# Cross-engine ordering around the per-pair q/k restacking, and column indexing of the token-shift buffer, in a fused attention and gated-FFN kernel in raw Bass

A Trainium2 kernel in raw Bass, reviewed for correctness before it was run.

## The reference

~~~python
import numpy as np
import jax
import jax.numpy as jnp
def _softmax(x, axis=-1):
    return jax.nn.softmax(x, axis=axis)
def _gelu(x):
    return jax.nn.gelu(x, approximate=True)
def _silu(x):
    return jax.nn.silu(x)
def _sigmoid(x):
    return jax.nn.sigmoid(x)
def _layernorm(x, axis=-1, eps=1e-05):
    m = jnp.mean(x, axis=axis, keepdims=True)
    v = jnp.var(x, axis=axis, keepdims=True)
    return (x - m) / jnp.sqrt(v + eps)
def _scatter_add(tgt, idx, src, axis=0):
    return tgt.at[idx].add(src)
def _segment_sum(src, seg, n):
    return jax.ops.segment_sum(src, seg, n)
kernel_name = 'mk_seq_postln_d1_jaxref_r8_f908d2'
def setup_inputs(seed: int=0):
    np.random.seed(seed)
    _w = jnp.asarray
    def _L0_attn_setup():
        import jax, jax.numpy as jnp
        import numpy as np
        B, S, H, N, D = (2, 256, 128, 16, 64)
        PAD = -30000.0
        key = jax.random.key(seed)
        kx, kqkv, kout, krpe = jax.random.split(key, 4)
        x = jax.random.normal(kx, (B, S, H), jnp.float32)
        qkv = jax.random.normal(kqkv, (H, 3, N, D), jnp.float32) * H ** (-0.5)
        out_w = jax.random.normal(kout, (N, D, H), jnp.float32) * (N * D) ** (-0.5)
        rpe_bias = jax.random.normal(krpe, (N, S), jnp.float32) * 0.02
        return {'x': x, 'qkv': qkv, 'out_w': out_w, 'rpe_bias': rpe_bias}
    _L0_attn_in = _L0_attn_setup()
    def _L0_ffn_setup():
        import jax, jax.numpy as jnp
        import numpy as np
        DIM = 128
        def _reference_tuple_inner(x, W_r, W_k, W_v, mu_r, mu_k):
            B, T, C = x.shape
            x_prev = jnp.concatenate([jnp.zeros((B, 1, C), x.dtype), x[:, :-1, :]], axis=1)
            xr = mu_r * x + (1.0 - mu_r) * x_prev
            xk = mu_k * x + (1.0 - mu_k) * x_prev
            r = jax.nn.sigmoid(jnp.einsum('btc,dc->btd', xr, W_r))
            k = jnp.einsum('btc,dc->btd', xk, W_k)
            k_act = jnp.square(jax.nn.relu(k))
            out = r * jnp.einsum('btc,dc->btd', k_act, W_v)
            new_state = x[:, -1, :]
            return (out, new_state)
        key = jax.random.key(seed)
        ks = jax.random.split(key, 6)
        B, T, C = (8, 256, DIM)
        x = jax.random.normal(ks[0], (B, T, C), dtype=jnp.float32)
        s = 1.0 / np.sqrt(C)
        W_r = jax.random.uniform(ks[1], (C, C), jnp.float32, -s, s)
        W_k = jax.random.uniform(ks[2], (C, C), jnp.float32, -s, s)
        W_v = jax.random.uniform(ks[3], (C, C), jnp.float32, -s, s)
        mu_r = jax.random.uniform(ks[4], (C,), jnp.float32)
        mu_k = jax.random.uniform(ks[5], (C,), jnp.float32)
        return {'x': x, 'W_r': W_r, 'W_k': W_k, 'W_v': W_v, 'mu_r': mu_r, 'mu_k': mu_k}
    _L0_ffn_in = _L0_ffn_setup()
    _d = {'L0_attn_x': _L0_attn_in['x'], 'L0_attn_qkv': _L0_attn_in['qkv'], 'L0_attn_out_w': _L0_attn_in['out_w'], 'L0_attn_rpe_bias': _L0_attn_in['rpe_bias'], 'L0_ffn_W_r': _L0_ffn_in['W_r'], 'L0_ffn_W_k': _L0_ffn_in['W_k'], 'L0_ffn_W_v': _L0_ffn_in['W_v'], 'L0_ffn_mu_r': _L0_ffn_in['mu_r'], 'L0_ffn_mu_k': _L0_ffn_in['mu_k']}
    _x0 = _d['L0_attn_x']
    _d['L0_attn_x'] = jax.random.normal(jax.random.fold_in(jax.random.key(seed), 1), (4, 1024, 128), dtype=_x0.dtype)
    del _x0
    return _d
def reference(L0_attn_x, L0_attn_qkv, L0_attn_out_w, L0_attn_rpe_bias, L0_ffn_W_r, L0_ffn_W_k, L0_ffn_W_v, L0_ffn_mu_r, L0_ffn_mu_k):
    def _L0_attn_ref(x, qkv, out_w, rpe_bias):
        import jax, jax.numpy as jnp
        import numpy as np
        B, S, H, N, D = (2, 256, 128, 16, 64)
        PAD = -30000.0
        q, k, v = jnp.einsum('bsx,xMnd->Mbnsd', x, qkv)
        s = x.shape[1]
        a = jnp.einsum('bnsd,bntd->bnst', q, k) * q.shape[-1] ** (-0.5)
        cum = jnp.cumsum(rpe_bias[:, :s], axis=-1)
        rel = jnp.arange(s)[:, None] - jnp.arange(s)[None, :]
        bias = jnp.where(rel >= 0, cum[:, jnp.clip(rel, 0)], PAD)
        a = jax.nn.softmax(a + bias, axis=-1)
        mix = jnp.einsum('bnst,bntd->bnsd', a, v)
        return jnp.einsum('bnsd,ndx->bsx', mix, out_w)
    def _L0_ffn_ref(x, W_r, W_k, W_v, mu_r, mu_k):
        import jax, jax.numpy as jnp
        import numpy as np
        DIM = 128
        def _reference_tuple_inner(x, W_r, W_k, W_v, mu_r, mu_k):
            B, T, C = x.shape
            x_prev = jnp.concatenate([jnp.zeros((B, 1, C), x.dtype), x[:, :-1, :]], axis=1)
            xr = mu_r * x + (1.0 - mu_r) * x_prev
            xk = mu_k * x + (1.0 - mu_k) * x_prev
            r = jax.nn.sigmoid(jnp.einsum('btc,dc->btd', xr, W_r))
            k = jnp.einsum('btc,dc->btd', xk, W_k)
            k_act = jnp.square(jax.nn.relu(k))
            out = r * jnp.einsum('btc,dc->btd', k_act, W_v)
            new_state = x[:, -1, :]
            return (out, new_state)
        return _reference_tuple_inner(x, W_r, W_k, W_v, mu_r, mu_k)[0]
    x = L0_attn_x
    x = _layernorm(x + _L0_attn_ref(x, L0_attn_qkv, L0_attn_out_w, L0_attn_rpe_bias), axis=-1)
    x = _layernorm(x + _L0_ffn_ref(x, L0_ffn_W_r, L0_ffn_W_k, L0_ffn_W_v, L0_ffn_mu_r, L0_ffn_mu_k), axis=-1)
    return x
_drawn_inputs = setup_inputs
def setup_inputs(seed=0):
    import zlib
    import numpy as np
    out = dict(_drawn_inputs(seed))
    spreads = {}
    factors = {'L0_attn_rpe_bias': 6.542, 'L0_ffn_W_r': 3.161, 'L0_ffn_mu_r': 6.247}
    for name, (base, spread) in spreads.items():
        noise = np.random.default_rng([zlib.crc32(name.encode()), seed]).standard_normal(out[name].shape)
        drawn = base * np.exp(spread * noise) if base else spread * noise
        out[name] = jnp.asarray(drawn.astype(out[name].dtype))
    for name, factor in factors.items():
        out[name] = (out[name] * factor).astype(out[name].dtype)
    return out
~~~

## The kernel before

This version failed with a data race:

~~~text
RaceCondition: Single-core race (core 0)
WRITE(q_hi) without proper synchronization with prior op READ(q_hi) that updates stacked1 to 112, but this WRITE only waited on stacked1 >= 96. The prior op is SDMA packets on HWDGE queue of SP (qSPDynamicHW) engines 0,1,2,3,4,5,6,7,8,9,10,11,12,13,14,15 (#39 on engine 0).
Prior Instruction I-110 :  SP DMACopy wait:S[scored]>=16 out=[dt.float32@q_st1_set:[[1024, 64], [1, 1024]]] in=[dt.float32@q_hi_set+65536:[[1024, 64], [1, 1024]]] queue=qSPDynamicHW mode=Copy oob_is_err=True cce_op=AluOpType.bypass single_packet=False ant_dge_precooked=False  update:S[stacked1]+=16
Current Instruction I-664 : ACT Activation wait:S[projected]>=R[Activation_tmp_661] out=[dt.float32r@q_hi_set:[[1024, 128], [1, 512]]] in=[dt.float32@ps_m_set:[[512, 128], [1, 512]], 0, -0.125, 0] func=ActivationFunctionType.Copy  update:S[hi_ready]++1
~~~

~~~python
import concourse.bass as bass
from concourse import mybir
from contextlib import ExitStack
F32 = mybir.dt.float32
F32R = mybir.dt.float32r
ALU = mybir.AluOpType
ACT = mybir.ActivationFunctionType
BATCH, SEQ, C = 4, 1024, 128
HEADS, D, SPAN = 16, 64, 256
P = 128
PAIRS = HEADS // 2
PAIR_STEPS = BATCH * PAIRS
TILES = SEQ // P
GROUP = 4
NEAR = SPAN + P
FAR = SEQ - NEAR
MASKED = 30000.0
EPS = 1e-5
SCALE = -(D ** -0.5)
ROWS = [(h, i) for g in range(TILES // GROUP) for h in range(2) for i in range(GROUP * g, GROUP * g + GROUP)]
NROWS = len(ROWS)
LEAD = 3
PSLOTS = 4
def bank_list():
    out = []
    for r, (_, i) in enumerate(ROWS):
        for b0 in range(0, i + 1, 4):
            out.append((r, b0, min(4, i + 1 - b0)))
    return out
BANKS = bank_list()
NBANKS = len(BANKS)
PROJ_SLOTS = (0, 2, 4, 6, 8, 10)
NPROJ = len(PROJ_SLOTS)
EP1, EP2, EP3, EP4 = 3, 5, 7, 9
MIX_FAR = 0
MIX_NEAR = 10
TILE_LAG = PAIRS + 1
CH = 13
def build(nc, x, qkv, out_w, rpe, w_r, w_k, w_v, mu_r, mu_k, out):
    seq_d = nc.dram_tensor("bias_by_distance", (HEADS, P, 4 * P), F32, kind="Internal").ap()
    toeplitz = bass.AP(seq_d.tensor, P - 1, [[P * 4 * P, HEADS], [4 * P - 1, P], [1, NEAR]])
    mix_d = nc.dram_tensor("mix_transposed", (PAIR_STEPS, P, SEQ), F32, kind="Internal").ap()
    xt_d = nc.dram_tensor("x_transposed", (BATCH, P, SEQ), F32, kind="Internal").ap()
    x_tiles = x.rearrange("b (t p) c -> p (b t) c", p=P)
    x_rows = x.rearrange("b s c -> (b s) c")
    out_rows = out.rearrange("b s c -> (b s) c")
    qkv_pairs = qkv.rearrange("c m (r h) d -> r c m (h d)", h=2)
    wo_pairs = out_w.rearrange("(r h) d c -> (h d) r c", h=2)
    with ExitStack() as ctx:
        def sb(name, shape, dt=F32):
            return ctx.enter_context(nc.sbuf_tensor(name, shape, dt))
        def ps(name, shape):
            return ctx.enter_context(nc.psum_tensor(name, shape, F32))
        def sem(name):
            return ctx.enter_context(nc.semaphore(name))
        ident = sb("ident", [P, P])
        wo = sb("wo", [P, PAIRS, C])
        w_t = sb("w_t", [P, 3, C])
        mu = sb("mu", [P, 4])
        eps = sb("eps", [P, 1])
        x_cur = sb("x_cur", [P, SEQ])
        w_cur = sb("w_cur", [P, 3, P])
        q_hi, q_lo, k_hi, k_lo = (sb(n, [P, SEQ], F32R) for n in ("q_hi", "q_lo", "k_hi", "k_lo"))
        v_new = sb("v_new", [P, TILES, P])
        q_st = [sb(f"q_st{h}", [P, SEQ], F32R) for h in range(2)]
        kh_st = [sb(f"kh_st{h}", [P, SEQ], F32R) for h in range(2)]
        kl_st = [sb(f"kl_st{h}", [P, SEQ], F32R) for h in range(2)]
        v_cur = sb("v_cur", [P, TILES, P])
        table = sb("table", [P, 2, SEQ])
        prob = sb("prob", [P, PSLOTS, SEQ])
        low = sb("low", [P, NROWS])
        total = sb("total", [P, NROWS])
        inv = sb("inv", [P, NROWS])
        pt = [[sb(f"pt{h}{g}", [P, GROUP * (g + 1), GROUP * P]) for g in range(2)] for h in range(2)]
        mix_sb = [sb(f"mix_sb{g}", [P, GROUP * P]) for g in range(2)]
        x_t = sb("x_t", [P, BATCH * SEQ])
        mix_tile = sb("mix_tile", [P, PAIRS, P])
        x_res = sb("x_res", [P, C])
        y1 = sb("y1", [P, C])
        x1 = sb("x1", [P, C])
        x1_t = sb("x1_t", [P, 1 + SEQ])
        shift = sb("shift", [P, 2, P])
        xr_t = sb("xr_t", [P, P])
        xk_t = sb("xk_t", [P, P])
        gate1, k_act, y2, o_tile = xr_t, xk_t, y1, x_res
        y3, gate = shift[:, 0, :], shift[:, 1, :]
        stats = sb("stats", [P, 2, 6])
        mv = sb("mv", [P, 2, 2])
        lnv = sb("lnv", [P, 2])
        rstd = sb("rstd", [P, 2])
        x_in = prob[:, :, :].rearrange("p a (t c) -> p (a t) c", c=C)
        rpe_in = pt[0][0][0:HEADS, 0, 0:SPAN]
        rpe_t = pt[0][0][:, 1, 0:2 * HEADS].rearrange("p (a n) -> p a n", a=2)
        upper = pt[1][0][:, 0:2, :]
        w_raw = pt[1][1][:, 0, 0:3 * C].rearrange("p (a c) -> p a c", a=3)
        seq_sb = pt[0][0][0:HEADS, 2, :]
        ps_s = [ps(f"ps_s{k}", [P, SEQ]) for k in range(2)]
        ps_t = [ps(f"ps_t{k}", [P, 4 * P]) for k in range(2)]
        ps_o = ps("ps_o", [P, GROUP * P])
        ps_m = ps("ps_m", [P, 4 * P])
        s_in_x, s_in_w, s_in_rpe, s_in_mu = sem("in_x"), sem("in_w"), sem("in_rpe"), sem("in_mu")
        s_const = sem("const")
        s_zero = sem("zero")
        s_setup_t = sem("setup_transposed")
        s_xt = sem("xt_copied")
        s_wt = sem("wt_copied")
        s_rpe_t = sem("rpe_t")
        s_seq_mm = sem("seq_matmul")
        s_seq = sem("seq_ready")
        s_seq_dram = sem("seq_in_dram")
        s_xt_dram = sem("xt_in_dram")
        s_mu = sem("mu_ready")
        s_load = sem("pair_loaded")
        s_proj = sem("projected")
        s_hi = sem("hi_ready")
        s_lo = sem("lo_ready")
        s_v = sem("v_ready")
        s_stack = [sem(f"stacked{h}") for h in range(2)]
        s_table = [sem(f"table{h}") for h in range(2)]
        s_vcur = sem("v_cur_loaded")
        s_score = sem("scored")
        s_biased = sem("biased")
        s_exp = sem("exped")
        s_inv = sem("inverted")
        s_norm = sem("normalised")
        s_tr = sem("transposed")
        s_ev = [sem("evacuated_dve"), sem("evacuated_act")]
        s_pv = sem("mixed")
        s_o = sem("mix_evacuated")
        s_mix_d = [sem(f"mix_in_dram{g}") for g in range(2)]
        s_xres, s_mixt = sem("x_res_loaded"), sem("mix_tile_loaded")
        s_e1, s_e4, s_e6, s_e8 = sem("out_projected"), sem("x1_transposed"), sem("rk_projected"), sem("v_projected")
        s_chain = sem("tile_chain")
        s_ln = sem("log_var")
        s_rstd = sem("rstd_ready")
        s_x1t = sem("x1_t_ready")
        s_sig = sem("exp_gate")
        s_store = sem("stored")
        s_own = sem("own_instruction")
        def lone(e):
            e.sem_inc(s_own, 1)
        def drive(e, step, tile):
            step(0, prev=False, tile_too=False, more=True)
            with e.Fori(1, TILE_LAG) as n:
                step(n, prev=True, tile_too=False, more=True)
            with e.Fori(TILE_LAG, PAIR_STEPS - 1) as n:
                step(n, prev=True, tile_too=True, more=True)
            step(PAIR_STEPS - 1, prev=True, tile_too=True, more=False)
            step(PAIR_STEPS, prev=True, tile_too=False, more=None)
            with e.Fori(PAIR_STEPS, PAIR_STEPS + TILE_LAG) as n:
                tile(n)
        def rows_ahead(n, more, slot):
            if slot + LEAD < NROWS:
                return [(n, slot + LEAD)]
            return [(n + 1, slot + LEAD - NROWS)] if more else []
        block = ctx.enter_context(nc.Block())
        @block.sync
        def _(sp):
            sp.dma_start(x_in[:, 0:TILES, :], x_tiles[:, 0:TILES, :]).then_inc(s_in_x, 16)
            sp.dma_start(rpe_in, rpe).then_inc(s_in_rpe, 16)
            sp.dma_start(w_cur[:, :, :], qkv_pairs[0, :, :, :]).then_inc(s_load, 16)
            sp.dma_start(x_in[:, TILES:, :], x_tiles[:, TILES:, :]).then_inc(s_in_x, 16)
            for n, w in enumerate((w_r, w_k, w_v)):
                sp.dma_start(w_raw[:, n, :], w).then_inc(s_in_w, 16)
            sp.dma_start(wo[:, :, :], wo_pairs).then_inc(s_in_w, 16)
            for n, m in enumerate((mu_r, mu_k)):
                sp.dma_start(mu[:, n:n + 1], m.rearrange("(c a) -> c a", a=1)).then_inc(s_in_mu, 16)
            sp.wait_ge(s_xt, 1)
            sp.dma_start(x_cur[:, :], x_t[:, 0:SEQ]).then_inc(s_load, 16)
            sp.wait_ge(s_seq, 2)
            copies = seq_sb.unsqueeze(1).broadcast_to([HEADS, P, 4 * P])
            sp.dma_start(seq_d[0:2, :, :], copies[0:2, :, :]).then_inc(s_seq_dram, 16)
            sp.wait_ge(s_seq_dram, 16)
            sp.wait_ge(s_zero, 1)
            for h in range(2):
                sp.dma_start(table[:, h, FAR:], toeplitz[h, :, :]).then_inc(s_table[h], 16)
            sp.dma_start(seq_d[2:, :, :], copies[2:, :, :]).then_inc(s_seq_dram, 16)
            def stack(h):
                own = slice(D * h, D * h + D)
                for dst, top, bottom in ((q_st[h], q_hi, q_lo), (kh_st[h], k_hi, k_hi), (kl_st[h], k_lo, k_lo)):
                    sp.dma_start(dst[0:D, :].bitcast(F32), top[own, :].bitcast(F32)).then_inc(s_stack[h], 16)
                    sp.dma_start(dst[D:P, :].bitcast(F32), bottom[own, :].bitcast(F32)).then_inc(s_stack[h], 16)
            sp.wait_ge(s_lo, 4)
            stack(0)
            stack(1)
            sp.wait_ge(s_v, 2)
            sp.dma_start(v_cur[:, :, :], v_new[:, :, :]).then_inc(s_vcur, 16)
            sp.wait_ge(s_xt, BATCH)
            sp.dma_start(xt_d.rearrange("b c s -> c b s"), x_t.rearrange("p (b s) -> p b s", b=BATCH)).then_inc(s_xt_dram, 16)
            sp.wait_ge(s_seq_dram, 32)
            sp.wait_ge(s_xt_dram, 16)
            def loads(m):
                sp.wait_ge(s_proj, NPROJ * m)
                lone(sp)
                sp.dma_start(w_cur[:, :, :], qkv_pairs[bass.ds(m % PAIRS, 1), :, :, :]).then_inc(s_load, 16)
                sp.dma_start(x_cur[:, :], xt_d[bass.ds(m // PAIRS % BATCH, 1), :, :]).then_inc(s_load, 16)
            def store_mix(n, g):
                sp.wait_ge(s_o, 2 * n + g + 2)
                lone(sp)
                sp.dma_start(mix_d[bass.ds(n, 1), :, GROUP * P * g:GROUP * P * (g + 1)], mix_sb[g][:, :])\
                    .then_inc(s_mix_d[g], 16)
            def tile_loads(n, tail=False):
                sp.wait_ge(s_store, 16 * (n - TILE_LAG) + 16)
                lone(sp)
                sp.dma_start(x_res[:, :], x_rows[bass.ds((n - TILE_LAG) * P, P), :]).then_inc(s_xres, 16)
                for g in range(2):
                    sp.wait_ge(s_mix_d[g], 16 * PAIR_STEPS + 16 if tail else 16 * n)
                    lone(sp)
                tiles = mix_d.rearrange("(b r) d (t s) -> b t d r s", r=PAIRS, s=P)
                e = n - TILE_LAG
                sp.dma_start(mix_tile[:, :, :], tiles[bass.ds(e // TILES, 1), bass.ds(e % TILES, 1), :, :, :])\
                    .then_inc(s_mixt, 16)
            def tile_store(n):
                sp.wait_ge(s_chain, CH * (n - TILE_LAG) + 2 * CH)
                lone(sp)
                sp.dma_start(out_rows[bass.ds((n - TILE_LAG) * P, P), :], o_tile[:, :]).then_inc(s_store, 16)
            def restack(n, h):
                rows = NROWS - GROUP * (1 - h)
                sp.wait_ge(s_score, NROWS * n + rows)
                stack(h)
                sp.wait_ge(s_biased, NROWS * n + rows + 2)
                lone(sp)
                sp.dma_start(table[:, h, FAR:],
                             toeplitz[bass.ds((n + 1) % PAIRS * 2 + h, 1), :, :]).then_inc(s_table[h], 16)
            loads(1)
            def step(n, prev, tile_too, more):
                if tile_too:
                    tile_loads(n)
                if prev and more is not None:
                    sp.wait_ge(s_v, 2 * n + 2)
                    sp.wait_ge(s_pv, 2 * n + 2)
                    sp.dma_start(v_cur[:, :, :], v_new[:, :, :]).then_inc(s_vcur, 16)
                if more:
                    sp.wait_ge(s_lo, 4 * n + 8)
                    restack(n, 0)
                if prev:
                    store_mix(n - 1, 1)
                if tile_too:
                    tile_store(n)
                if more:
                    loads(n + 2)
                    restack(n, 1)
                if more is not None:
                    store_mix(n, 0)
            def tile(n):
                tile_loads(n, tail=True)
                tile_store(n)
            drive(sp, step, tile)
            sp.wait_ge(s_store, 16 * BATCH * TILES + 16)
        @block.gpsimd
        def _(pool):
            pool.memset(ident[:, :], 0.0).then_inc(s_const, 1)
            pool.wait_ge(s_const, 1)
            pool.affine_select(out=ident[:, :], in_=ident[:, :], compare_op=ALU.not_equal, fill=1.0, base=0,
                               pattern=[[-1, P]], channel_multiplier=1).then_inc(s_const, 1)
            pool.memset(upper, 1.0).then_inc(s_const, 1)
            pool.wait_ge(s_const, 3)
            pool.affine_select(out=upper, in_=upper, compare_op=ALU.is_gt, fill=0.0, base=-(NEAR - 1),
                               pattern=[[P, 2], [1, 4 * P]], channel_multiplier=1).then_inc(s_const, 1)
            pool.memset(table[:, :, 0:FAR], 0.0).then_inc(s_zero, 1)
            pool.memset(x1_t[:, 0:1], 0.0).then_inc(s_zero, 1)
            pool.memset(eps[:, :], EPS).then_inc(s_zero, 1)
            def normalise(n, r):
                width = P * (ROWS[r][1] + 1)
                pool.wait_ge(s_inv, NROWS * n + r + 1)
                row = prob[:, r % PSLOTS, 0:width]
                nc.gpsimd.tensor_tensor(row, row, inv[:, r:r + 1].broadcast_to([P, width]), ALU.mult)\
                    .then_inc(s_norm, 1)
            with pool.Fori(0, PAIR_STEPS) as n:
                for r in range(NROWS):
                    normalise(n, r)
        @block.scalar
        def _(act):
            nc.scalar.preload_act_table_set("natural_log_exp_and_others")
            for g in range(BATCH):
                act.wait_ge(s_setup_t, g + 1)
                nc.scalar.activation(x_t[:, SEQ * g:SEQ * g + SEQ], ps_s[g % 2][:, :], ACT.Copy).then_inc(s_xt, 1)
            def project(m, c):
                act.wait_ge(s_proj, NPROJ * m + c + 1)
                if c < 4:
                    dst, scale = (q_hi, SCALE) if c < 2 else (k_hi, 1.0)
                    half = slice(512 * (c % 2), 512 * (c % 2) + 512)
                    nc.scalar.activation(dst[:, half], ps_m[:, :], ACT.Copy, scale=scale).then_inc(s_hi, 1)
                else:
                    half = slice(4 * (c - 4), 4 * (c - 4) + 4)
                    if c == 4 and not (isinstance(m, int) and m == 0):
                        act.wait_ge(s_vcur, 16 * m)
                    nc.scalar.activation(v_new[:, half, :], ps_m[:, :].rearrange("p (t d) -> p t d", d=P),
                                         ACT.Copy).then_inc(s_v, 1)
            def exps(n, r):
                width = P * (ROWS[r][1] + 1)
                act.wait_ge(s_biased, NROWS * n + r + 3)
                row = prob[:, r % PSLOTS, 0:width]
                nc.scalar.activation(row, row, ACT.Exp, bias=low[:, r:r + 1], scale=-1.0,
                                     accum_out=total[:, r:r + 1]).then_inc(s_exp, 1)
            def evacuate(n, k):
                r, b0, nb = BANKS[k]
                h, i = ROWS[r]
                g = i // GROUP
                act.wait_ge(s_pv, 2 * n + g + 1)
                act.wait_ge(s_tr, NBANKS * (n + 1) + k + 1)
                nc.scalar.activation(pt[h][g][:, b0:b0 + nb, P * (i % GROUP):P * (i % GROUP) + P],
                                     ps_t[1][:, 0:nb * P].rearrange("p (b s) -> p b s", s=P),
                                     ACT.Copy).then_inc(s_ev[1], 1)
            def tile_step(n, slot):
                e = n - TILE_LAG
                for which, at in ((0, EP1 + 1), (1, EP4 + 1)):
                    if slot == at:
                        act.wait_ge(s_chain, CH * (e + 1) + (3 if which == 0 else 12))
                        nc.scalar.activation(lnv[:, which:which + 1], mv[:, which, 1:2], ACT.Ln,
                                             bias=eps[:, 0:1]).then_inc(s_ln, 1)
                        act.wait_ge(s_ln, 2 * e + which + 1)
                        nc.scalar.activation(rstd[:, which:which + 1], lnv[:, which:which + 1], ACT.Exp,
                                             scale=-0.5).then_inc(s_rstd, 1)
                if slot == EP2:
                    act.wait_ge(s_e4, e + 1)
                    lone(act)
                    nc.scalar.activation(x1_t[:, bass.ds(1 + n % TILES * P, P)], ps_m[:, 0:P], ACT.Copy)\
                        .then_inc(s_x1t, 1)
                if slot == EP3:
                    act.wait_ge(s_e6, e + 1)
                    nc.scalar.activation(gate, ps_m[:, 0:P], ACT.Exp, scale=-1.0)
                    nc.scalar.activation(k_act[:, :], ps_m[:, P:2 * P], ACT.Relu).then_inc(s_sig, 1)
            for c in range(NPROJ):
                project(0, c)
            act.wait_ge(s_zero, 3)
            for r in range(LEAD):
                exps(0, r)
            def step(n, prev, tile_too, more):
                if more is None:
                    return
                for slot in range(NROWS):
                    if more and slot in PROJ_SLOTS:
                        project(n + 1, PROJ_SLOTS.index(slot))
                    for row in rows_ahead(n, more, slot):
                        exps(*row)
                    for k in range(1, NBANKS, 2):
                        if BANKS[k][0] == slot:
                            evacuate(n, k)
                    if tile_too:
                        tile_step(n, slot)
            def tile(n):
                for slot in range(NROWS):
                    tile_step(n, slot)
            drive(act, step, tile)
        @block.vector
        def _(dve):
            dve.sem_inc(s_biased, 2)
            dve.sem_inc(s_ev[0], 1)
            dve.sem_inc(s_ev[1], 1)
            dve.sem_inc(s_o, 1)
            dve.sem_inc(s_chain, CH)
            dve.sem_inc(s_store, 16)
            dve.sem_inc(s_mix_d[0], 16)
            dve.sem_inc(s_mix_d[1], 16)
            dve.wait_ge(s_in_mu, 32)
            nc.vector.tensor_scalar(mu[:, 2:4], mu[:, 0:2], -1.0, 1.0, ALU.mult, ALU.add).then_inc(s_mu, 1)
            nc.vector.memset(seq_sb[:, NEAR:], MASKED).then_inc(s_seq, 1)
            dve.wait_ge(s_rpe_t, 1)
            nc.vector.tensor_copy(rpe_t, ps_t[0][:, 0:2 * HEADS].rearrange("p (a n) -> p a n", a=2)).then_inc(s_rpe_t, 1)
            dve.wait_ge(s_seq_mm, 1)
            nc.vector.tensor_copy(seq_sb[:, 0:NEAR], ps_t[1][0:HEADS, 0:NEAR]).then_inc(s_seq, 1)
            dve.wait_ge(s_wt, 1)
            nc.vector.tensor_copy(w_t[:, :, :], ps_o[:, 0:3 * P].rearrange("p (a n) -> p a n", a=3)).then_inc(s_wt, 1)
            def project(m, c):
                dve.wait_ge(s_hi, 4 * m + c + 1)
                hi, lo, scale = (q_hi, q_lo, SCALE) if c < 2 else (k_hi, k_lo, 1.0)
                half = slice(512 * (c % 2), 512 * (c % 2) + 512)
                nc.vector.scalar_tensor_tensor(out=lo[:, half], in0=ps_m[:, :], scalar=scale,
                                               in1=hi[:, half].bitcast(F32), op0=ALU.mult, op1=ALU.subtract)\
                    .then_inc(s_lo, 1)
            def bias(n, r):
                h, i = ROWS[r]
                width = P * (i + 1)
                if i % GROUP == 0:
                    dve.wait_ge(s_table[h], 16 * n + 16)
                before = (r - PSLOTS) % NROWS
                dve.wait_ge(s_tr, NBANKS * (n if before > r else n + 1) + sum(b[0] <= before for b in BANKS))
                dve.wait_ge(s_score, NROWS * n + r + 1)
                lone(dve)
                nc.vector.tensor_tensor_reduce(prob[:, r % PSLOTS, 0:width], ps_s[r % 2][:, 0:width],
                                               table[:, h, SEQ - width:], 1.0, 3.0e38, ALU.add, ALU.min,
                                               low[:, r:r + 1]).then_inc(s_biased, 1)
            def invert(n, r):
                dve.wait_ge(s_exp, NROWS * n + r + 1)
                nc.vector.reciprocal(inv[:, r:r + 1], total[:, r:r + 1]).then_inc(s_inv, 1)
            def evacuate(n, k):
                r, b0, nb = BANKS[k]
                h, i = ROWS[r]
                g = i // GROUP
                dve.wait_ge(s_pv, 2 * n + g + 1)
                dve.wait_ge(s_tr, NBANKS * (n + 1) + k + 1)
                nc.vector.tensor_copy(pt[h][g][:, b0:b0 + nb, P * (i % GROUP):P * (i % GROUP) + P],
                                      ps_t[0][:, 0:nb * P].rearrange("p (b s) -> p b s", s=P)).then_inc(s_ev[0], 1)
            def store_mix(n, g):
                dve.wait_ge(s_pv, 2 * n + g + 3)
                dve.wait_ge(s_mix_d[g], 16 * n + 16)
                nc.vector.tensor_copy(mix_sb[g][:, :], ps_o[:, :]).then_inc(s_o, 1)
            def tile_step(n, slot):
                e = n - TILE_LAG
                def link(ins, k):
                    ins.then_inc(s_chain, 1)
                    dve.wait_ge(s_chain, CH * (e + 1) + k)
                if slot == EP1:
                    dve.wait_ge(s_e1, e + 1)
                    dve.wait_ge(s_xres, 16 * e + 16)
                    link(nc.vector.tensor_tensor(y1[:, :], ps_m[:, 0:C], x_res[:, :], ALU.add), 1)
                    link(nc.vector.bn_stats(stats[:, 0, :], y1[:, :]), 2)
                    lone(dve)
                    nc.vector.bn_aggr(mv[:, 0, :], stats[:, 0, :]).then_inc(s_chain, 1)
                if slot == EP1 + 1:
                    dve.wait_ge(s_rstd, 2 * e + 1)
                    nc.vector.tensor_scalar(x1[:, :], y1[:, :], mv[:, 0, 0:1], rstd[:, 0:1],
                                            ALU.subtract, ALU.mult).then_inc(s_chain, 1)
                if slot == EP2 + 1:
                    dve.wait_ge(s_x1t, e + 1)
                    for a, dst in enumerate((xr_t, xk_t)):
                        ins = nc.vector.tensor_scalar(shift[:, a, :], x1_t[:, bass.ds(n % TILES * P, P)],
                                                      mu[:, 2 + a:3 + a], None, ALU.mult)
                        if a == 1:
                            link(ins, 5)
                    for a, dst in enumerate((xr_t, xk_t)):
                        ins = nc.vector.scalar_tensor_tensor(out=dst[:, :], in0=x1_t[:, bass.ds(1 + n % TILES * P, P)],
                                                             scalar=mu[:, a:a + 1], in1=shift[:, a, :],
                                                             op0=ALU.mult, op1=ALU.add)
                    ins.then_inc(s_chain, 1)
                if slot == EP3 + 1:
                    dve.wait_ge(s_sig, e + 1)
                    nc.vector.tensor_tensor(k_act[:, :], k_act[:, :], k_act[:, :], ALU.mult)
                    link(nc.vector.tensor_scalar(gate1[:, :], gate, 1.0, None, ALU.add), 7)
                if slot == EP4:
                    link(nc.vector.reciprocal(gate, gate1[:, :]), 8)
                    dve.wait_ge(s_e8, e + 1)
                    link(nc.vector.tensor_tensor(y2[:, :], ps_m[:, 0:C], gate, ALU.mult), 9)
                    link(nc.vector.tensor_tensor(y3, y2[:, :], x1[:, :], ALU.add), 10)
                    link(nc.vector.bn_stats(stats[:, 1, :], y3), 11)
                    lone(dve)
                    nc.vector.bn_aggr(mv[:, 1, :], stats[:, 1, :]).then_inc(s_chain, 1)
                if slot == EP4 + 1:
                    dve.wait_ge(s_rstd, 2 * e + 2)
                    nc.vector.tensor_scalar(o_tile[:, :], y3, mv[:, 1, 0:1], rstd[:, 1:2],
                                            ALU.subtract, ALU.mult).then_inc(s_chain, 1)
            for c in range(4):
                project(0, c)
            for r in range(LEAD):
                bias(0, r)
                if r:
                    invert(0, r - 1)
            def step(n, prev, tile_too, more):
                if more is None:
                    store_mix(n - 1, 1)
                    return
                for slot in range(NROWS):
                    if more and slot in PROJ_SLOTS[:4]:
                        project(n + 1, PROJ_SLOTS.index(slot))
                    for row in rows_ahead(n, more, slot):
                        bias(*row)
                    for row in rows_ahead(n, more, slot - 1):
                        invert(*row)
                    if prev and slot == MIX_FAR + TILES:
                        store_mix(n - 1, 1)
                    if slot == MIX_NEAR + GROUP:
                        store_mix(n, 0)
                    for k in range(0, NBANKS, 2):
                        if BANKS[k][0] == slot:
                            evacuate(n, k)
                    if tile_too:
                        tile_step(n, slot)
            def tile(n):
                for slot in range(NROWS):
                    tile_step(n, slot)
            drive(dve, step, tile)
        @block.tensor
        def _(pe):
            pe.wait_ge(s_const, 2)
            pe.wait_ge(s_in_rpe, 16)
            for a in range(2):
                ins = nc.tensor.transpose(ps_t[0][:, HEADS * a:HEADS * a + HEADS],
                                          pt[0][0][0:HEADS, 0, P * a:P * a + P], ident[0:HEADS, 0:HEADS])
            ins.then_inc(s_rpe_t, 1)
            for g in range(BATCH):
                pe.wait_ge(s_in_x, 16 if g == 0 else 32)
                if g >= 2:
                    pe.wait_ge(s_xt, g - 1)
                for t in range(TILES):
                    ins = nc.tensor.transpose(ps_s[g % 2][:, P * t:P * t + P], x_in[:, TILES * g + t, :], ident[:, :])
                ins.then_inc(s_setup_t, 1)
            pe.wait_ge(s_rpe_t, 2)
            pe.wait_ge(s_const, 4)
            for a in range(2):
                ins = nc.tensor.matmul(ps_t[1][0:HEADS, :], rpe_t[:, a, :], upper[:, a, :], start=(a == 0), stop=(a == 1))
            ins.then_inc(s_seq_mm, 1)
            pe.wait_ge(s_in_w, 64)
            for a in range(3):
                ins = nc.tensor.transpose(ps_o[:, P * a:P * a + P], w_raw[:, a, :], ident[:, :])
            ins.then_inc(s_wt, 1)
            def project(m, c, tile_too):
                if c == 0:
                    pe.wait_ge(s_load, 32 * m + 32)
                    if not (isinstance(m, int) and m == 0):
                        pe.wait_ge(s_v, 2 * m)
                elif c < 5:
                    pe.wait_ge(s_lo, 4 * m + c)
                else:
                    pe.wait_ge(s_v, 2 * m + 1)
                if tile_too:
                    e = m - 1 - TILE_LAG
                    if c == 2:
                        pe.wait_ge(s_chain, CH * (e + 1) + 1)
                    if c == 3:
                        pe.wait_ge(s_x1t, e + 1)
                    if c == 4:
                        pe.wait_ge(s_sig, e + 1)
                    if c == 5:
                        pe.wait_ge(s_chain, CH * (e + 1) + 9)
                if c < 4:
                    ins = nc.tensor.matmul(ps_m[:, :], w_cur[:, c // 2, :], x_cur[:, 512 * (c % 2):512 * (c % 2) + 512],
                                           start=True, stop=True)
                else:
                    for t in range(4):
                        at = P * (4 * (c - 4) + t)
                        ins = nc.tensor.matmul(ps_m[:, P * t:P * t + P], x_cur[:, at:at + P], w_cur[:, 2, :],
                                               start=True, stop=True)
                ins.then_inc(s_proj, 1)
            def score(n, r):
                h, i = ROWS[r]
                if i % GROUP == 0:
                    pe.wait_ge(s_stack[h], 96 * n + 96)
                pe.wait_ge(s_biased, NROWS * n + r + 1)
                for c0 in range(0, P * (i + 1), 512):
                    cols = slice(c0, c0 + max(256, min(512, P * (i + 1) - c0)))
                    for k_st in (kh_st[h], kl_st[h]):
                        ins = nc.tensor.matmul(ps_s[r % 2][:, cols], q_st[h][:, P * i:P * i + P], k_st[:, cols],
                                               start=(k_st is kh_st[h]), stop=(k_st is kl_st[h]))
                ins.then_inc(s_score, 1)
            def transpose(n, r):
                pe.wait_ge(s_norm, NROWS * n + r + 1)
                for k in (k for k in range(NBANKS) if BANKS[k][0] == r):
                    _, b0, nb = BANKS[k]
                    pe.wait_ge(s_ev[k % 2], NBANKS // 2 * n + k // 2 + 1)
                    for b in range(nb):
                        at = P * (b0 + b)
                        ins = nc.tensor.transpose(ps_t[k % 2][:, P * b:P * b + P], prob[:, r % PSLOTS, at:at + P],
                                                  ident[:, :])
                    ins.then_inc(s_tr, 1)
            def mix(n, g, j):
                if j == 0:
                    if g == 0:
                        pe.wait_ge(s_vcur, 16 * n + 16)
                    for which in range(2):
                        pe.wait_ge(s_ev[which], NBANKS // 2 * n + (4 if g == 0 else 12) + 1)
                    pe.wait_ge(s_o, 2 * n + g + 1)
                    lone(pe)
                last = GROUP * (g + 1) - 1
                c0 = P * max(0, j - GROUP * g)
                for h in range(2):
                    ins = nc.tensor.matmul(ps_o[D * h:D * h + D, c0:], v_cur[:, j, D * h:D * h + D],
                                           pt[h][g][:, j, c0:], start=(j == 0), stop=(j == last))
                if j == last:
                    ins.then_inc(s_pv, 1)
            def tile_step(n, slot, more=False):
                e = n - TILE_LAG
                chunks = sum(at <= slot for at in PROJ_SLOTS)
                if more and slot in (EP1, EP2, EP3):
                    pe.wait_ge(s_lo, 4 * (n + 1) + chunks)
                if more and slot == EP4:
                    pe.wait_ge(s_v, 2 * (n + 1) + chunks - 4)
                if slot == EP1:
                    pe.wait_ge(s_chain, CH * (e + 1))
                    pe.wait_ge(s_mixt, 16 * e + 16)
                    for p in range(PAIRS):
                        ins = nc.tensor.matmul(ps_m[:, 0:C], mix_tile[:, p, :], wo[:, p, :],
                                               start=(p == 0), stop=(p == PAIRS - 1))
                    ins.then_inc(s_e1, 1)
                if slot == EP2:
                    pe.wait_ge(s_chain, CH * (e + 1) + 4)
                    nc.tensor.transpose(ps_m[:, 0:P], x1[:, :], ident[:, :]).then_inc(s_e4, 1)
                if slot == EP3:
                    pe.wait_ge(s_chain, CH * (e + 1) + 6)
                    nc.tensor.matmul(ps_m[:, 0:P], xr_t[:, :], w_t[:, 0, :], start=True, stop=True)
                    nc.tensor.matmul(ps_m[:, P:2 * P], w_t[:, 1, :], xk_t[:, :], start=True, stop=True)\
                        .then_inc(s_e6, 1)
                if slot == EP4:
                    pe.wait_ge(s_chain, CH * (e + 1) + 7)
                    nc.tensor.matmul(ps_m[:, 0:C], k_act[:, :], w_t[:, 2, :], start=True, stop=True).then_inc(s_e8, 1)
            pe.sem_inc(s_tr, NBANKS)
            pe.sem_inc(s_pv, 2)
            pe.wait_ge(s_wt, 2)
            for c in range(NPROJ):
                project(0, c, False)
            for r in range(LEAD):
                score(0, r)
            def step(n, prev, tile_too, more):
                if more is None:
                    for j in range(TILES):
                        mix(n - 1, 1, j)
                    return
                for slot in range(NROWS):
                    if more and slot in PROJ_SLOTS:
                        project(n + 1, PROJ_SLOTS.index(slot), tile_too)
                    for row in rows_ahead(n, more, slot):
                        score(*row)
                    if tile_too:
                        tile_step(n, slot, more)
                    if prev and 0 <= slot - MIX_FAR < TILES:
                        mix(n - 1, 1, slot - MIX_FAR)
                    if 0 <= slot - MIX_NEAR < GROUP:
                        mix(n, 0, slot - MIX_NEAR)
                    transpose(n, slot)
            def tile(n):
                for slot in range(NROWS):
                    tile_step(n, slot)
            drive(pe, step, tile)
_INS = ['L0_attn_x', 'L0_attn_qkv', 'L0_attn_out_w', 'L0_attn_rpe_bias', 'L0_ffn_W_r', 'L0_ffn_W_k', 'L0_ffn_W_v',
        'L0_ffn_mu_r', 'L0_ffn_mu_k']
def kernel(**inputs):
    import numpy as _np
    import concourse.bacc as _bacc
    from concourse import mybir as _mybir
    from concourse.bass_utils import run_bass_kernel_spmd as _run
    nc = _bacc.Bacc("TRN2", target_bir_lowering=False, num_devices=1)
    arrays, args = {}, []
    for name in _INS:
        a = _np.ascontiguousarray(inputs[name])
        arrays[f"in_{name}"] = a
        args.append(nc.dram_tensor(f"in_{name}", a.shape, _mybir.dt.from_np(a.dtype), kind="ExternalInput").ap())
    shape = inputs['L0_attn_x'].shape
    args.append(nc.dram_tensor("out_y", shape, _mybir.dt.float32, kind="ExternalOutput").ap())
    build(nc, *args)
    r = _run(nc, [arrays], core_ids=[0])
    return r.results[0]["out_y"]
~~~

## The change

The kernel pipelines 32 (batch, head-pair) attention steps across all engines, with the post-LN and FFN work for one 128-token tile interleaved nine steps behind. This revision makes ScalarE wait until both heads' restacking DMAs have read the split q/k buffers before it projects the next pair into them. It also indexes the transposed activation buffer `x1_t` by the tile number `n - TILE_LAG`, so that the token shift starts each batch at the zero column. A separate instruction now carries the SP wait ahead of the first restack.

~~~diff
--- before.py
+++ after.py
@@ -231,8 +231,9 @@
                     sp.wait_ge(s_pv, 2 * n + 2)
                     sp.dma_start(v_cur[:, :, :], v_new[:, :, :]).then_inc(s_vcur, 16)
                 if more:
                     sp.wait_ge(s_lo, 4 * n + 8)
+                    lone(sp)
                     restack(n, 0)
                 if prev:
                     store_mix(n - 1, 1)
                 if tile_too:
@@ -275,8 +276,11 @@
             for g in range(BATCH):
                 act.wait_ge(s_setup_t, g + 1)
                 nc.scalar.activation(x_t[:, SEQ * g:SEQ * g + SEQ], ps_s[g % 2][:, :], ACT.Copy).then_inc(s_xt, 1)
             def project(m, c):
+                if c == 0 and not (isinstance(m, int) and m == 0):
+                    for h in range(2):
+                        act.wait_ge(s_stack[h], 96 * m)
                 act.wait_ge(s_proj, NPROJ * m + c + 1)
                 if c < 4:
                     dst, scale = (q_hi, SCALE) if c < 2 else (k_hi, 1.0)
                     half = slice(512 * (c % 2), 512 * (c % 2) + 512)
@@ -314,9 +318,9 @@
                                              scale=-0.5).then_inc(s_rstd, 1)
                 if slot == EP2:
                     act.wait_ge(s_e4, e + 1)
                     lone(act)
-                    nc.scalar.activation(x1_t[:, bass.ds(1 + n % TILES * P, P)], ps_m[:, 0:P], ACT.Copy)\
+                    nc.scalar.activation(x1_t[:, bass.ds(1 + (n - TILE_LAG) % TILES * P, P)], ps_m[:, 0:P], ACT.Copy)\
                         .then_inc(s_x1t, 1)
                 if slot == EP3:
                     act.wait_ge(s_e6, e + 1)
                     nc.scalar.activation(gate, ps_m[:, 0:P], ACT.Exp, scale=-1.0)
@@ -414,14 +418,14 @@
                                             ALU.subtract, ALU.mult).then_inc(s_chain, 1)
                 if slot == EP2 + 1:
                     dve.wait_ge(s_x1t, e + 1)
                     for a, dst in enumerate((xr_t, xk_t)):
-                        ins = nc.vector.tensor_scalar(shift[:, a, :], x1_t[:, bass.ds(n % TILES * P, P)],
+                        ins = nc.vector.tensor_scalar(shift[:, a, :], x1_t[:, bass.ds((n - TILE_LAG) % TILES * P, P)],
                                                       mu[:, 2 + a:3 + a], None, ALU.mult)
                         if a == 1:
                             link(ins, 5)
                     for a, dst in enumerate((xr_t, xk_t)):
-                        ins = nc.vector.scalar_tensor_tensor(out=dst[:, :], in0=x1_t[:, bass.ds(1 + n % TILES * P, P)],
+                        ins = nc.vector.scalar_tensor_tensor(out=dst[:, :], in0=x1_t[:, bass.ds(1 + (n - TILE_LAG) % TILES * P, P)],
                                                              scalar=mu[:, a:a + 1], in1=shift[:, a, :],
                                                              op0=ALU.mult, op1=ALU.add)
                     ins.then_inc(s_chain, 1)
                 if slot == EP3 + 1:
~~~

## The check

The check is the build for the chip, then a run in the instruction-level simulator with its race detector on. The run must end, and the outputs must be finite and agree with the reference within bounds. The ways it can end:

A. it passes
B. a data race: two accesses to the same memory (SBUF, PSUM or DRAM) that nothing orders, a PSUM bank conflict among them
C. a semaphore race: a wait that different increments can meet, or an increment or clear that is not ordered with a wait and can change what the wait sees
D. deadlock or hang: instructions wait on each other for ever, whether the build finds the cycle, the simulator stops, or the run times out
E. NaN or inf turns up in an output or on the way
F. wrong values: finite, but they differ from the reference by more than the check allows
G. a read of memory that was never written or still holds another tile's data, or an access out of bounds
H. the build refuses the kernel: no space, an operand or instruction that the hardware rules do not allow, or a check of the builder such as low-precision accumulation
I. the chip stops the program with an error

## The review, before the run

**The reported race (q_hi, k_hi, q_lo, k_lo).** ACT writes the hi halves, DVE writes the lo halves, and SP DMAs in `stack(h)` read them.
- Each `stack(h)` is six DMAs of 16, or 96. The setup stack serves pair 0 and `restack(n, h)` serves pair n+1, so all reads of pair m-1 are finished at `96 * m`. That is exactly `act.wait_ge(s_stack[h], 96 * m)`, for both heads.
- For m=2 the wait is 192, which covers the DMA that took `stacked1` to 112.
- Chunks 1 to 3 follow in ACT order. DVE's lo writes wait on `s_hi`, so they inherit the order.
- RAW: SP waits `s_lo >= 4n+8` before restacking.

**Does the new wait deadlock?** In step n, slot 0, ACT needs `restack(n-1, 1)`.
- Ahead of it, SP needs `tile_store(n-1)` (DVE slot 10), `loads(n+1)` (PE slot 10) and `s_score >= 16n` (PE slot 12). All belong to step n-1.
- ACT has already issued `exps(n, 0..2)` and the row-15 evacuation. There is no cycle.
- For m=1 the setup stacks suffice.

**x1_t.** Tile e = n-9. ACT writes columns 1+128(e%8) onward. DVE reads the previous tokens from 128(e%8) and the current ones from one column later.
- For e=0 the read starts at the zeroed column 0. The old `n % TILES` would have started at unwritten column 128.
- For e%8=7 the last column is 1024, inside 1+SEQ.
- At e=8 it wraps to the zero column, as the reference's per-batch shift requires.
- ACT and DVE use the same formula, and `s_x1t >= e+1` orders them.

**ps_m, shared by projection and tile work.**
- EP1, EP2 and EP3 wait `s_lo` at 4(n+1)+2, +3 and +4. EP4 waits `s_v` at 2(n+1)+1.
- The return waits are chain+1, `s_x1t`, `s_sig` and chain+9 before chunks 2 to 5.
- At n=31 these `more` waits vanish. ACT's last `v_new` copy precedes `exps(30,13)`, which reaches PE through `s_inv` and `s_norm`.

**s_chain.** The increments are 3 at EP1, 1, 2, 1, 5 at EP4 and 1, which total 13 = CH. The waits at +3, +4, +6, +7, +9 and +12 match.

**Reused buffers.**
- `v_cur`: reload waits `s_pv >= 2n+2`, the end of `mix(n-1,1)`.
- `v_new`: `s_vcur >= 16m`.
- `q_st`, `kh_st`, `kl_st`: 16n+12 or 16n+16 scored rows. Row 11 is head 0's last.
- `table`: 16n+14 or 16n+18, with the seed of 2 in `s_biased`.
- `pt`: `s_pv >= 2n+g+1`. `mix_sb`: `s_mix_d`. `ps_t`: 12 evacuations per parity, seeded by 1. `prob`: `s_tr` of row r-4.
- `x_res` and `o_tile`: `s_store` before reload.
- `mix_d`: the wait for 16n covers pairs 0 to n-2, so e=8b has all eight pairs.

**Drain.** Steps cover e=0..22 and the tail covers e=23..31. The final store count is 16·32+16.

**Numerics.** Scores are negated; `table` holds total minus cumsum, a per-head constant that softmax ignores, and zero beyond distance 255 matches the clamped lookup. With the enlarged `W_r` and `mu_r`, r has a standard deviation near 8. `exp(-r)` therefore stays far from overflow.

**Build.** Three consecutive register waits before an instruction already occur at PE's EP1, and `e % TILES` is already used on SP. The added `lone(sp)` bumps a semaphore nobody waits on.

**Least trusted place.** The tile chain never ran before the earlier stop, and some results rest on in-order completion behind a later increment: `shift[:, 0, :]`, `xr_t`, the ACT write of `gate`, and the `k_act` square. Vector and Scalar are strict FIFO according to the Trainium skill's "PSUM — Partial Sum Buffer". Every consumer waits on a later increment from the same engine, so the order should be accepted.

Chances: A 0.68, B 0.12, C 0.04, D 0.04, E 0.01, F 0.05, G 0.01, H 0.04, I 0.01

Forecast: A

## The result

The version passed the check.

## Why

**The reported race.** In the setup, `stack(1)` issues six DMAs of 16, which takes `stacked1` to 96. The DMA that takes it to 112 is therefore the first of `restack(0, 1)`, reading `q_hi[64:128]` for pair 1. That restack comes after `sp.wait_ge(s_lo, 4 * n + 8)`, so pair 1's hi and lo halves are already written. The first write it can race with is `project(2, 0)`, in slot 0 of step 1.

Only a narrow place was open. On PE, `score(1, 0)` is issued in slot 13 of step 0 and waits for 192 on `stacked0`, so PE order already covered head 0. Head 1's wait is at row 4, issued in slot 1 of step 1, after `project(2, 0)` in slot 0. The writer thus knew only `stacked1 >= 96`, as the tool says. Chunks 1 to 3 come after that slot.

**Why the new wait is exact.** `act.wait_ge(s_stack[h], 96 * m)` asks for m complete stacks per head, and m=2 gives 192. No DMA of a later stack can fill the count early. Pair m's stack needs `s_lo` at 4m+4, which needs pair m's own hi halves, and those come after this wait. DVE's lo writes follow through `dve.wait_ge(s_hi, 4 * m + c + 1)`.

- `96 * (m - 1)` would bring the race back (not run).
- `96 * m + 96` would deadlock (not run). ACT would stand at the head of `project(m, 0)`, before its hi write. SP's stack of pair m stands behind the `s_lo` wait. ACT would wait for SP's DMAs, and SP for lo halves that need ACT's write.

**Why it does not hang.** In slot 0 of step n, ACT needs `restack(n-1, 1)`. That needs all 16n rows scored, reached by PE at slot 12 of step n-1. The SP entries ahead of it need only work of step n-1 or earlier. Nothing there waits for ACT's step n.

**x1_t.** Tile work starts at n=9, tile 0. `(n - TILE_LAG) % TILES` gives 0, so DVE's shifted read begins at the column set by `pool.memset(x1_t[:, 0:1], 0.0)`. Tile 7 ends at column 1024, inside `1 + SEQ`, and tile 8 returns to the zero column as a new batch must. The old `n % TILES` gave 1 at n=9, so the shifted read would have started at column 128, which nothing had written (not run: the earlier version is shown only to its race). Changing the ACT write but not both DVE reads would have read other columns than those written (not run).

**Shared PSUM.** In the tile steps that still project, `ps_m` passes between projection and tile work by the `s_lo` and `s_v` waits in PE's `tile_step`, and back by the `tile_too` waits in `project`. `ps_s` is guarded by `pe.wait_ge(s_biased, NROWS * n + r + 1)`; with the seed of 2 this means the bias of row r-2 is done. The four allocations `ps_s`, `ps_t`, `ps_o` and `ps_m` fill 4+2+1+1 = 8 banks.

**Not settled.** No run leaves out the added `lone(sp)`, the head-0 wait or the index change alone. The pass shows that the change as a whole suffices. By the PE order above, the head-0 wait looks redundant.

## On a chip

The pass leaves open Vector and Scalar places where an earlier result is covered only by a later increment of the same engine, such as `shift[:, 0, :]`, `xr_t`, the ACT write of `gate`, and the `k_act` square. The Trainium skill's "VectorE: DVE Perf Modes" measured stale same-engine reads on trn2 between two consecutive Vector instructions with no semaphore, and found that a semaphore or one intervening instruction removes them, which favours `shift[:, 0, :]`. No chip run is shown.

## The review in hindsight

The review was right. The deciding step was counting the stacks: "all reads of pair m-1 are finished at `96 * m`", set against the tool's 112, followed by a check that everything `restack(n-1, 1)` needs belongs to step n-1. Working the `x1_t` index at tiles 0, 7 and 8 closed the second change.

One thing was left coarse. The review treated both heads and all four buffers alike. PE's order shows that only chunk 0 against head 1's stack was open, because `score` waits for head 0's stack in slot 13 and for head 1's only in slot 1 of the next step. That would have explained why the tool named `stacked1`. The review also did not say why no later DMA can fill the `s_stack` count early, a point its conclusion needs. Neither gap changes the forecast.

## What to carry to other kernels

When a DMA reads a staging buffer that another engine refills, check that the refill is ordered after that DMA's semaphore at the full cumulative count, by the refilling engine's own wait or through another engine's; a wait that reaches it through a third engine may come one slot too late for one of several readers. Work out the count for the first trip that can collide, and check that no later DMA on the same semaphore can fill the count early, since the Trainium skill's "DMA: Bandwidth & Descriptors" warns that its early increments can satisfy the wait. Before adding such a wait, list what the awaited DMA itself needs and confirm that none of it lies behind the waiter.
